# Four selective-scan layers over 2-D feature maps, four scan directions each

A Trainium2 kernel in Tile, and a series of changes to it. Each change is traced through the code, then its result is given.

The kernel runs four layers over eight 48 by 48 images, taken as four pairs. For each pair `prologue` normalises, projects, convolves and stores the projections in the DRAM tiles `xd` and `xb`. `run` then walks units of `Chunk` or `Edge` through loads on `nc.sync`, exponentials on ScalarE, scans, and sums accumulated in PSUM by TensorE, and `epilogue` reads `yd` and finishes the pair. The generators of the next and the finished pair are stepped between units, so the order in which Python traces them fixes which read follows which write, and dependencies between traced accesses supply the waits. The last layer scans only the two ends of each sequence, and a runtime test of `faded` repeats it in full when the decays have not reached zero.

## The inputs

The reference program's inputs, by name, type and shape:

~~~text
x: float32 [8, 48, 48, 96]
L0_conv_in_proj_w: float32 [384, 96]
L0_conv_conv_w: float32 [192, 1, 3, 3]
L0_conv_conv_b: float32 [192]
L0_conv_x_proj_weight: float32 [4, 38, 192]
L0_conv_dt_projs_weight: float32 [4, 192, 6]
L0_conv_dt_projs_bias: float32 [4, 192]
L0_conv_A_logs: float32 [768, 16]
L0_conv_Ds: float32 [768]
L0_conv_out_norm_w: float32 [192]
L0_conv_out_norm_b: float32 [192]
L0_conv_out_proj_w: float32 [96, 192]
L1_conv_in_proj_w: float32 [384, 96]
L1_conv_conv_w: float32 [192, 1, 3, 3]
L1_conv_conv_b: float32 [192]
L1_conv_x_proj_w: float32 [4, 48, 192]
L1_conv_dt_proj_w: float32 [4, 192, 16]
L1_conv_dt_proj_b: float32 [4, 192]
L1_conv_A_logs: float32 [768, 16]
L1_conv_Ds: float32 [768]
L1_conv_ln_gamma: float32 [192]
L1_conv_ln_beta: float32 [192]
L1_conv_out_proj_w: float32 [96, 192]
L2_conv_in_proj_w: float32 [384, 96]
L2_conv_conv_w: float32 [192, 1, 3, 3]
L2_conv_conv_b: float32 [192]
L2_conv_x_proj_w: float32 [4, 38, 192]
L2_conv_dt_proj_w: float32 [4, 192, 6]
L2_conv_dt_proj_b: float32 [4, 192]
L2_conv_A_logs: float32 [768, 16]
L2_conv_Ds: float32 [768]
L2_conv_out_norm_g: float32 [192]
L2_conv_out_norm_b: float32 [192]
L2_conv_out_proj_w: float32 [96, 192]
L3_conv_in_proj_w: float32 [96, 384]
L3_conv_conv_w: float32 [192, 1, 3, 3]
L3_conv_conv_b: float32 [192]
L3_conv_x_proj_w: float32 [192, 38]
L3_conv_dt_proj_w: float32 [6, 192]
L3_conv_dt_proj_b: float32 [192]
L3_conv_A_log: float32 [192, 16]
L3_conv_D_skip: float32 [192]
L3_conv_out_proj_w: float32 [192, 96]
L3_conv_ln_g: float32 [192]
L3_conv_ln_b: float32 [192]
~~~

## The kernel

This version passes the check below. Parts that the changes do not touch are left out, as marked.

~~~python
from contextlib import ExitStack
import concourse.bass as bass
import concourse.tile as tile
from concourse import mybir
from concourse._compat import with_exitstack
F32 = mybir.dt.float32
BF16 = mybir.dt.bfloat16
AF = mybir.ActivationFunctionType
ALU = mybir.AluOpType
ENGINES = (
    mybir.EngineType.PE, mybir.EngineType.DVE, mybir.EngineType.Activation,
    mybir.EngineType.Pool, mybir.EngineType.SP,
)
P = 128
NB, H, W, DM = 8, 48, 48, 96
L = H * W
DIN = 192
NS = 16
NLAYER = 4
NPAIR = NB // 2
RANKS = (6, 16, 6, 6)
GROUP = 3
GN_EPS = 1e-5
LN_EPS = 1e-5
DECAY_EPS = 1e-12
LOG_ZERO = -104.0
EDGE = 4 * W
QUAD = 4
PAIRED = NS // 2
ROWS = 10
CHUNKS = [(r * W, min(ROWS, H - r) * W) for r in range(0, H, ROWS)]
NCH = len(CHUNKS)
BANK = 512
SCAN = 16 * W
SCANS = [(s, min(SCAN, L - s)) for s in range(0, L, SCAN)]
EROWS = 3
ECHUNKS = [(r * W, min(EROWS, H - r) * W) for r in range(0, H, EROWS)]
C_CONVW, C_CONVB, C_DTB, C_ALOG, C_D, C_G, C_B = 0, 9, 10, 14, 78, 82, 83
NPAR = 84
def nx(rank):
    return 2 * rank + 4 * NS
def weight_columns(rank):
    o, at = {}, 0
    for name, n in (
        ("inw", 2 * DIN),
        ("xp", 2 * 2 * nx(rank)),
        ("dtw", 4 * DIN),
        ("outw", 2 * DM),
        ("par", 2 * NPAR),
    ):
        o[name] = (at, at + n)
        at += n
    return o, at
@with_exitstack
def ss2d_layers_kernel(ctx: ExitStack, tc: tile.TileContext, x_in, consts, weights, out):
    nc = tc.nc
    cpool = ctx.enter_context(tc.tile_pool(name="const", bufs=1))
    wpool = ctx.enter_context(tc.tile_pool(name="w", bufs=2))
    dpool = ctx.enter_context(tc.tile_pool(name="diag", bufs=1))
    upool = ctx.enter_context(tc.tile_pool(name="u", bufs=4))
    ddpool = ctx.enter_context(tc.tile_pool(name="dd", bufs=2))
    ypool = ctx.enter_context(tc.tile_pool(name="y", bufs=1))
    rpool = ctx.enter_context(tc.tile_pool(name="brow", bufs=2))
    cbpool = ctx.enter_context(tc.tile_pool(name="cb", bufs=9))
    bbpool = ctx.enter_context(tc.tile_pool(name="bb", bufs=3))
    apool = ctx.enter_context(tc.tile_pool(name="da", bufs=4))
    capool = ctx.enter_context(tc.tile_pool(name="carry", bufs=2))
    gnpool = ctx.enter_context(tc.tile_pool(name="gn", bufs=3))
    tmp = ctx.enter_context(tc.tile_pool(name="tmp", bufs=3))
    sm1 = ctx.enter_context(tc.tile_pool(name="sm1", bufs=1))
    sm2 = ctx.enter_context(tc.tile_pool(name="sm2", bufs=2))
    dram = ctx.enter_context(tc.tile_pool(name="dram", bufs=2, space=bass.MemoryType.DRAM))
    pacc = ctx.enter_context(tc.tile_pool(name="pacc", bufs=1, space=bass.MemoryType.PSUM))
    pb = ctx.enter_context(tc.tile_pool(name="pb", bufs=2, space=bass.MemoryType.PSUM))
    psum = ctx.enter_context(tc.tile_pool(name="psum", bufs=2, space=bass.MemoryType.PSUM))
    nc.scalar.preload_act_table_set("natural_log_exp_and_others")
    cst = cpool.tile([P, 2 * P + DM], F32, name="cst")
# ... lines 78 to 81 left out
    ones = cpool.tile([P, 1], F32, name="ones")
    nc.gpsimd.memset(ones, 1.0)
    minus = cpool.tile([P, 1], F32, name="minus")
    nc.gpsimd.memset(minus, -1.0)
    ln_eps = cpool.tile([P, 1], F32, name="ln_eps")
    nc.gpsimd.memset(ln_eps, LN_EPS)
    gn_eps = cpool.tile([P, 1], F32, name="gn_eps")
    nc.gpsimd.memset(gn_eps, GN_EPS)
    faded = cpool.tile([P, NPAIR * 12], F32, name="faded")
    decay_eps = cpool.tile([P, 1], F32, name="decay_eps")
    nc.gpsimd.memset(decay_eps, DECAY_EPS)
    PARTS = 3
    NR = PARTS * NS
    pick = cpool.tile([2 * NR, 2, NS], BF16, name="pick")
    sel = cpool.tile([P, 2, NS], F32, name="sel")
    for b in range(2):
        nc.vector.tensor_reduce(
            sel[:, b, :],
            ident[:, NR * b : NR * b + NR].rearrange("p (k n) -> p n k", k=PARTS),
            mybir.AxisListType.X,
            ALU.add,
        )
    nc.vector.tensor_copy(pick, sel[: 2 * NR])
    less = cst[:, P : 2 * P]
    unit = cpool.tile([P, 64], BF16, name="unit")
    nc.gpsimd.memset(unit, 0.0)
    nc.gpsimd.memset(unit[0:1], 1.0)
    unit_row = cpool.tile([P, 1], BF16, name="unit_row")
    nc.gpsimd.memset(unit_row, 1.0)
    twin = cpool.tile([P, 64], F32, name="twin")
    nc.vector.tensor_add(twin, ident[:, 0:64], ident[:, 64:P])
    mine = cpool.tile([P, 2], F32, name="mine")
    nc.vector.tensor_reduce(
        mine, ident.rearrange("p (b q) -> p b q", b=2), mybir.AxisListType.X, ALU.add
    )
    off = cpool.tile([P, P], F32, name="off")
    nc.scalar.activation(off, mean_w, AF.Copy, scale=-1.0)
    off_2 = cpool.tile([P, 2, P], F32, name="off_2")
    off_22 = cpool.tile([P, P], F32, name="off_22")
    for b in range(2):
        nc.scalar.activation(off_2[:, b, :], off, AF.Copy, scale=mine[:, b : b + 1])
        nc.scalar.copy(off_22[:, 64 * b : 64 * b + 64], off_2[:, b, 0:64])
    centre = cpool.tile([P, P], F32, name="centre")
    nc.vector.tensor_add(centre, ident, off)
    centre_22 = cpool.tile([P, P], F32, name="centre_22")
    nc.vector.tensor_add(centre_22, ident, off_22)
    nc.scalar.activation(less, ident, AF.Copy, scale=-1.0)
    minus_group = cpool.tile([DM, DM], F32, name="minus_group")
    nc.scalar.activation(minus_group, group_w, AF.Copy, scale=-1.0)
    class Layer:
        def __init__(self, l):
            self.l = l
            self.rank = r = RANKS[l]
            self.nx = nx(r)
            cols, n = weight_columns(r)
            wt = wpool.tile([P, n], F32, name=f"w_{l}", tag="w")
            nc.sync.dma_start(wt, weights[l])
            part = {k: wt[:, a:b] for k, (a, b) in cols.items()}
            self.inw = part["inw"][0:DM]
            self.xp = part["xp"].rearrange("p (t f m) -> p t f m", t=2, f=2)
            self.dtw = part["dtw"].rearrange("p (k d) -> p k d", k=4)
            self.outw = part["outw"].rearrange("p (t c) -> p t c", t=2)
            self.par = part["par"].rearrange("p (t c) -> p t c", t=2)
            self.diag = None
        def derive(self):
            l = self.l
            self.outw_2 = wpool.tile([P, 2, DM], F32, name=f"outw2_{l}", tag="outw2")
# ... lines 149 to 153 left out
            self.a = wpool.tile([P, 2, 4 * NS], F32, name=f"a_{l}", tag="a")
# ... lines 155 to 157 left out
            self.a2 = wpool.tile([P, 2, 2, 4, PAIRED], F32, name=f"a2_{l}", tag="a2")
# ... lines 159 to 167 left out
            self.amax = wpool.tile([P, 2, 4], F32, name=f"amax_{l}", tag="amax")
# ... lines 169 to 172 left out
            self.dsum = wpool.tile([P, 2], F32, name=f"dsum_{l}", tag="dsum")
# ... lines 174 to 177 left out
            self.skip = wpool.tile([P, 2, P], F32, name=f"skip_{l}", tag="skip")
# ... lines 179 to 182 left out
            self.diag = dpool.tile([P, 2, 9, P], F32, name=f"diag_{self.l}", tag="diag")
# ... lines 184 to 191 left out
        def column(self, t, c):
            return self.par[:, int(t == 2), c : c + 1]
# ... lines 194 to 196 left out
    def x_store(l, p):
        if (l, p) not in xs:
            xs[l, p] = dram.tile([2, DM, L], F32, name=f"xs_{l}_{p}", tag=f"xs{p}")
        return xs[l, p]
    def silu(o, i, **kw):
        with tc.issue_after(nc.scalar.activation(o, i, AF.Silu, **kw).ins):
            nc.scalar.preload_act_table_set("natural_log_exp_and_others")
    def bank():
        return psum.tile([P, BANK], F32, name="ps", tag="ps")
    def ends(z):
        return z.rearrange("... (a m) -> ... a m", m=EDGE)[..., 0 : L // EDGE : L // EDGE - 1, :]
    place = {"tiles": 3}
    GATED, READY = "gated", "ready"
    def prologue(l, p, short=False, first=False):
        ly = layers[l]
        gn = gnpool.tile([DM, 2, 2], F32, name=f"gn_{l}_{p}", tag="gn")
        xd = dram.tile([2, 2, ly.nx, L], F32, name=f"xd_{l}_{p}", tag=f"xd{ly.rank}")
        xb = dram.tile([2, 2, PARTS, 2, NS, L], BF16, name=f"xb_{l}_{p}", tag="xb")
        u = [None, None, None]
        state[l, p] = {"gn": gn, "xd": xd, "xb": xb, "u": u}
        src = x_store(l, p)
        def padded(name):
            pad = tmp.tile([P, H + 2, W + 2], F32, name=name, tag="tmp")
            nc.gpsimd.memset(pad[:, 0 : H + 2 : H + 1, :], 0.0)
            nc.gpsimd.memset(pad[:, 1 : H + 1, 0 : W + 2 : W + 1], 0.0)
            return pad
        def convolve(pad, t):
            while place["tiles"] < t and not first:
                yield GATED
            u[t] = upool.tile([P, L], F32, name=f"u_{l}_{p}_{t}", tag="u")
            for c0, m in CHUNKS:
                r0, nr = c0 // W, m // W
                ps = bank()
                for j in range(9):
                    dy, dx = divmod(j, 3)
                    nc.tensor.matmul(
                        ps[:, :m],
                        ly.diag[:, int(t == 2), j, :],
                        pad[:, r0 + dy : r0 + dy + nr, dx : dx + W],
                        start=(j == 0),
                        stop=(j == 8),
                    )
                    yield True
                nc.scalar.activation(
                    u[t][:, c0 : c0 + m], ps[:, :m], AF.Identity, bias=ly.column(t, C_CONVB)
                )
                yield
            silu(u[t], u[t])
            yield
        if ly.diag is None:
            for _ in range(4):
                yield
            yield from ly.derive()
        pad2 = padded(f"pad2_{l}_{p}")
        for b in range(2):
            x = tmp.tile([DM, L], F32, name=f"x_{l}_{p}_{b}", tag="tmp")
            if l == 0:
                loaded = []
                def load(c0, m):
                    ld = sm2.tile([P, 4, DM], F32, name="ld", tag="ld")
                    nc.sync.dma_start(
                        ld[: m // 4],
                        x_in[2 * p + b, c0 : c0 + m, :].rearrange("(q j) c -> q j c", j=4),
                    )
                    loaded.append(ld)
# ... lines 262 to 265 left out
                for i, (c0, m) in enumerate(CHUNKS):
                    q, ld = m // 4, loaded[i]
                    ps = bank()
                    for j in range(4):
                        nc.tensor.transpose(
                            ps[0:DM, j * q : (j + 1) * q], ld[:q, j, :], ident[:q, :q]
                        )
                    yield True
                    nc.scalar.copy(
                        x[:, c0 : c0 + m].rearrange("c (q j) -> c j q", j=4),
                        ps[0:DM, :m].rearrange("c (j q) -> c j q", j=4),
                    )
                    if i + 2 < NCH:
                        load(*CHUNKS[i + 2])
                    yield
            for c0, m in CHUNKS:
                piece = slice(c0, c0 + m)
                if l == 0:
                    nc.sync.dma_start(src[b, :, piece], x[:, piece])
                else:
                    nc.sync.dma_start(x[:, piece], src[b, :, piece])
                yield
            for _ in range(2):
                yield
            st = sm1.tile([DM, NCH, 6], F32, name="st", tag="st")
            for i, (c0, m) in enumerate(CHUNKS):
                nc.vector.bn_stats(st[:, i, :], x[:, c0 : c0 + m])
                if i % 2 == 1:
                    yield
            mv = sm1.tile([DM, 2], F32, name="mv", tag="mv")
# ... lines 296 to 300 left out
            mg = sm1.tile([DM, 1], F32, name="mg", tag="mg")
            nc.scalar.copy(mg, ps[0:DM, 0:1])
            dv = sm1.tile([DM, 1], F32, name="dv", tag="dv")
# ... lines 304 to 310 left out
            nc.scalar.activation(scale, ps[0:DM, 0:1], AF.Ln, bias=gn_eps[0:DM])
            nc.scalar.activation(scale, scale, AF.Exp, scale=-0.5)
            nc.scalar.activation(shift, mg, AF.Copy, scale=scale)
            nc.scalar.activation(x, x, AF.Identity, bias=shift, scale=scale)
            yield
            pad = padded(f"pad_{l}_{p}_{b}")
            q0 = 64 * b
            for c0, m in CHUNKS:
                r0, nr = c0 // W, m // W
                rows = slice(1 + r0, 1 + r0 + nr)
                ps = bank()
                nc.tensor.matmul(
                    ps[:, :m], ly.inw[:, 0:P], x[:, c0 : c0 + m], start=True, stop=True
                )
                yield True
                nc.scalar.copy(
                    pad[:, rows, 1 : W + 1], ps[:, :m].rearrange("p (r w) -> p r w", w=W)
                )
                yield
                ps = bank()
                nc.tensor.matmul(
                    ps[q0 : q0 + 64, :m], ly.inw[:, P:DIN], x[:, c0 : c0 + m], start=True, stop=True
                )
                yield True
# ... lines 335 to 341 left out
        yield from convolve(pad2, 2)
        def later(i, held, f, *args):
            steps.setdefault(i, []).append((held, f, args))
        def parts_of(o, ph, b, src, dst, rows, m):
            got = {}
            def fetch():
                got["raw"] = raw = sm1.tile([P, L // 4], F32, name="raw", tag="raw")
                for d in range(2):
                    nc.sync.dma_start(raw[rows * d : rows * d + rows, :m], src(d))
            def part_0():
                got["parts"] = parts = sm1.tile([P, PARTS, L // 4], BF16, name="parts", tag="parts")
                nc.scalar.copy(parts[: 2 * rows, 0, :m], got["raw"][: 2 * rows, :m])
            def rest_0():
                raw, at = got["raw"], slice(0, 2 * rows)
                nc.gpsimd.tensor_sub(raw[at, :m], raw[at, :m], got["parts"][at, 0, :m])
            def part_1():
                nc.scalar.copy(got["parts"][: 2 * rows, 1, :m], got["raw"][: 2 * rows, :m])
            def part_2():
                parts, at = got["parts"], slice(0, 2 * rows)
                nc.gpsimd.tensor_sub(parts[at, 2, :m], got["raw"][at, :m], parts[at, 1, :m])
            def store():
                for d in range(2):
                    nc.sync.dma_start(dst(d), got["parts"][rows * d : rows * d + rows, :, :m])
            for i, f in ((0, fetch), (3, part_0), (4, rest_0), (7, part_1), (8, part_2), (11, store)):
                later(o + i, False, f)
        def project(ps, ph, b, half, z, o):
            q = slice(64 * b, 64 * b + 64)
            w = ly.xp[:, 0, ph, :] if half == 0 else ly.xp[q, 1, ph, :]
            z = z(u[b]) if half == 0 else z(u[2])[q]
            nc.tensor.matmul(ps[: ly.nx, o], w, z, start=(half == 0), stop=(half == 1))
        def x_projection(i, ph, b):
            o, got = 15 * i, {}
            def put(ps, c0, m):
                if "xt" not in got:
                    got["xt"] = tmp.tile([ly.nx, L], F32, name=f"xt_{l}_{p}_{ph}_{b}", tag="tmp")
                xt, r0, nr = got["xt"], c0 // W, m // W
                if ph == 0:
                    nc.scalar.copy(xt[:, c0 : c0 + m], ps[: ly.nx, :m])
                else:
                    nc.scalar.copy(
                        xt.rearrange("p (w h) -> p h w", h=H)[:, r0 : r0 + nr, :],
                        ps[: ly.nx, :m].rearrange("p (r w) -> p r w", w=W),
                    )
            def mul(half, c0, m):
                if half == 0:
                    got["ps"] = bank()
                project(got["ps"], ph, b, half, lambda z: z[:, c0 : c0 + m], slice(0, m))
            for j, (c0, m) in enumerate(CHUNKS):
                later(o + 3 * j, True, mul, 0, c0, m)
                later(o + 3 * j + 1, True, mul, 1, c0, m)
                later(o + 3 * j + 2, False, lambda *a: put(got["ps"], *a), c0, m)
            def store(c0, m):
                nc.sync.dma_start(xd[ph, b, :, c0 : c0 + m], got["xt"][:, c0 : c0 + m])
            for j, (c0, m) in enumerate(CHUNKS):
                later(o + 3 * j + 3 if ph == 0 else o + 14 + j // 2, False, store, c0, m)
            row = 2 * ly.rank
            parts_of(
                o + 24, ph, b,
                lambda d: xd[ph, b, row + 2 * NS * d : row + 2 * NS * d + NS, :].rearrange(
                    "n (q m) -> (n q) m", q=4
                ),
                lambda d: xb[ph, b, :, d].rearrange("k n (q m) -> (n q) k m", q=4),
                4 * NS, L // 4,
            )
        def x_projection_of_ends(i, ph, b):
            o, got = 9 * i, {}
            def mul():
                got["ps"] = ps = bank()
                for e in range(2):
                    def end(z):
                        if ph == 0:
                            return z[:, e * (L - EDGE) : e * (L - EDGE) + EDGE]
                        w0 = e * (W - EDGE // H)
                        return z.rearrange("p (h w) -> p w h", w=W)[:, w0 : w0 + EDGE // H, :]
                    for half in range(2):
                        project(ps, ph, b, half, end, slice(e * EDGE, e * EDGE + EDGE))
            def put():
                xt = tmp.tile([ly.nx, 2 * EDGE], F32, name=f"xe_{l}_{p}_{ph}_{b}", tag="tmp")
                nc.scalar.copy(xt, got["ps"][: ly.nx, : 2 * EDGE])
                nc.sync.dma_start(
                    ends(xd[ph, b]), xt.rearrange("n (e m) -> n e m", e=2)
                )
# ... lines 424 to 426 left out
            def end(d):
                return slice(0, EDGE) if d == 0 else slice(L - EDGE, L)
# ... lines 429 to 434 left out
        def x_projections(*which):
            for i, (ph, b) in enumerate(which):
                (x_projection_of_ends if short else x_projection)(i, ph, b)
            for i in range(max(steps) + 1):
                held = False
                for holds, f, args in steps.get(i, ()):
                    f(*args)
                    held = held or holds
                yield held
            steps.clear()
# ... lines 445 to 453 left out
    HALF = SCAN // 2
    def load_dt(c):
        r = layers[c.l].rank
        c.dts = sm1.tile([64, SCAN], F32, name="dts", tag="dts")
        for b in c.batches:
            q0 = 32 * b if c.t == 2 else 0
            nc.sync.dma_start(
                c.dts[q0 : q0 + r, : c.m],
                state[c.l, c.p]["xd"][c.ph, b, c.d * r : (c.d + 1) * r, c.c0 : c.c0 + c.m],
            )
    def prepare(c):
        l, p, t, ph, d = c.l, c.p, c.t, c.ph, c.d
        ly, s = layers[l], state[l, p]
        k, r = ph + 2 * d, ly.rank
        dl = ddpool.tile([P, 2, SCAN], F32, name="dl", tag="dl")[:, :, : c.m]
        du = ddpool.tile([P, 2, SCAN], F32, name="du", tag="du")[:, :, : c.m]
        c.dl, c.du = ([z[:, 0], z[:, 1]] for z in (dl, du))
        u = s["u"][t]
        if ph == 1:
            u = u.rearrange("p (h w) -> p w h", w=W)
        if c.dts is None:
            load_dt(c)
        dts = c.dts
        for z in range(0, c.m, HALF):
# ... lines 478 to 489 left out
            yield
            e, w1, lg, x = du[:, 0, at], du[:, 1, at], dl[:, 0, at], dl[:, 1, at]
            bias = ly.column(t, C_DTB + k)
            nc.scalar.activation(e, v, AF.Abs, bias=bias)
            nc.scalar.activation(x, v, AF.Relu, bias=bias)
            nc.scalar.activation(e, e, AF.Exp, scale=-1.0)
            yield
            nc.scalar.activation(lg, e, AF.Ln, bias=ones)
            nc.scalar.activation(w1, e, AF.Identity, bias=ones)
            yield
            v = bank()[:, :m]
            for g in range(2):
                nc.tensor.matmul(
                    v[64 * g : 64 * g + 64], unit, unit_row.to_broadcast([P, m]),
                    start=True, stop=False,
                )
            for w, z1 in ((less, w1), (ident, e), (ident, lg), (ident, x)):
                for g in range(2):
                    half = slice(64 * g, 64 * g + 64)
                    nc.tensor.matmul(v[half], w[:, half], z1, start=False, stop=(z1 is x))
                if z1 is e or z1 is x:
                    yield
            def times_u(o):
                if ph == 0:
                    nc.vector.tensor_mul(o, v, u[:, c.c0 + z : c.c0 + z + m])
                    return
                r0 = (c.c0 + z) // H
                nc.vector.tensor_mul(
                    o.rearrange("p (w h) -> p w h", h=H),
                    v.rearrange("p (w h) -> p w h", h=H),
                    u[:, r0 : r0 + m // H, :],
                )
            if isinstance(c, Edge):
                nc.scalar.copy(c.dl[0], v)
                times_u(c.du[0])
                c.sum_up()
                c.ready = True
                yield
                return
            for g in range(2):
                for h in range(2):
                    nc.scalar.copy(dl[64 * h : 64 * h + 64, g, at], v[64 * g : 64 * g + 64])
            if z + m == c.m:
                if l == NLAYER - 1:
                    c.sum_up()
                c.ready = True
            yield
            times_u(du[:, 0, at])
            yield
            for h in (1, 0):
                nc.scalar.copy(du[64 * h : 64 * h + 64, 1, at], du[64:P, 0, at])
            nc.scalar.copy(du[64:P, 0, at], du[0:64, 0, at])
            if z + m < c.m:
                yield
    def pieces(m):
        return [(z, min(BANK, m - z)) for z in range(0, m, BANK)]
    def spread_rows(o, rows, batches, states):
        for h, (b, n) in enumerate(zip(batches, states)):
            nc.tensor.matmul(
                o[64 * h : 64 * h + 64], pick[:, b, n : n + 1].to_broadcast([2 * NR, 64]), rows,
                start=True, stop=True,
            )
    late_act, late_sums, late_stores = [], [], []
    def store_some(n):
        for _ in range(min(n, len(late_stores))):
            o, z, at = late_stores.pop(0)
            nc.sync.dma_start(o[:, at], z[:, at])
    def collected():
        some = bool(late_sums)
        while late_sums:
            late_sums.pop(0)()
        return some
    def catch_up():
        while late_act:
            nc.scalar.copy(*late_act.pop(0))
    class Chunk:
        def __init__(self, l, p, t, ph, d, i, group, turned):
            self.l, self.p, self.t, self.ph, self.d, self.group = l, p, t, ph, d, group
            self.c0, self.m = SCANS[i if d == 0 else len(SCANS) - 1 - i]
            self.first, self.last = i == 0, i == len(SCANS) - 1
            self.turned, self.turns = turned, self.last and d == 0
            self.batches = range(2) if t == 2 else (t,)
            self.brow = self.acc = self.dts = None
            self.ready = False
            self.cb, self.da, self.rq, self.b = {}, {}, {}, {}
        def sum_up(self):
            for g, f in enumerate(self.dl):
                f = f if self.d == 0 else f[:, ::-1]
                nc.vector.tensor_tensor_scan(
                    f, ones.to_broadcast([P, self.m]), f,
                    0.0 if self.first else self.group["sum", g], ALU.mult, ALU.add,
                )
                self.group["sum", g] = z = capool.tile([P, 1], F32, name="sum", tag=f"sum{g}")
                nc.scalar.copy(z, f[:, self.m - 1 : self.m])
        def pooled(self, n):
            return n in (2, 4, 7, 9, 12, 15) and self.l < NLAYER - 1
        def states(self, n):
            return n // 2, n // 2 + PAIRED
        def fetch(self, o, first, n):
            xd = state[self.l, self.p]["xd"]
            b = n % 2 if self.t == 2 else self.t
            for h, i in enumerate(self.states(n)):
                row = 2 * layers[self.l].rank + 2 * NS * self.d + first + i
                nc.sync.dma_start(
                    o[64 * h : 64 * h + 64, : self.m],
                    xd[self.ph, b, row : row + 1, self.c0 : self.c0 + self.m].to_broadcast(
                        [64, self.m]
                    ),
                )
        def load_b(self, n):
            if not self.pooled(n):
                return
            self.b[n] = b = bbpool.tile([P, SCAN], F32, name="bb", tag="bb")
            self.fetch(b, 0, n)
        def weigh(self, n):
            if self.pooled(n):
                b = self.b[n][:, : self.m]
                nc.gpsimd.tensor_mul(b, b, self.du[n % 2])
        def load_rows(self):
            if self.brow is not None:
                return
            self.brow = rpool.tile([2 * NR, SCAN], BF16, name="brow", tag="brow")
            for j, b in enumerate(range(2) if self.t == 2 else (self.t, self.t)):
                nc.sync.dma_start(
                    self.brow[NR * j : NR * j + NR, : self.m],
                    state[self.l, self.p]["xb"][
                        self.ph, b, :, self.d, :, self.c0 : self.c0 + self.m
                    ],
                )
        def load(self, n):
            if n == 0:
                self.load_rows()
            self.cb[n] = cb = cbpool.tile([P, SCAN], F32, name="cb", tag="cb")
            self.fetch(cb, NS, n)
        def decay(self, n):
            if not self.pooled(n):
                self.exp(n, apool.tile([P, SCAN], F32, name="da", tag="da"))
        def exp(self, n, da):
            self.da[n] = da = da[:, : self.m]
            k, i = self.ph + 2 * self.d, n // 2
            nc.scalar.activation(
                da, self.dl[n % 2], AF.Exp,
                scale=layers[self.l].a2[:, int(self.t == 2), n % 2, k, i : i + 1],
            )
        def spread(self, n):
            if self.l == NLAYER - 1:
                self.rq[n] = rq = bbpool.tile([P, SCAN], F32, name="rq", tag="bb")[:, : self.m]
                nc.scalar.activation(rq, self.da[n], AF.Ln, bias=decay_eps)
                nc.scalar.activation(rq, rq, AF.Exp, scale=-1.0)
            if self.pooled(n):
                self.exp(n, pb.tile([P, 2 * BANK], F32, name="b", tag="b"))
                return
            self.b[n] = b = pb.tile([P, 2 * BANK], F32, name="b", tag="b")
# ... lines 643 to 670 left out
        def halves(self, z):
            return z.rearrange("p (a m) -> p a m", a=2)
        def y_part(self, y):
            if self.ph == 0:
                return self.halves(y[:, self.c0 : self.c0 + self.m])
            w0, nw = self.c0 // H, self.m // H
            return y.rearrange("p (h w) -> p w h", w=W)[:, w0 : w0 + nw, :].rearrange(
                "p (a w) h -> p a w h", a=2
            )
        def begin_sum(self):
# ... lines 681 to 684 left out
            self.acc = pacc.tile([P, 2, BANK], F32, name="acc", tag="acc")
# ... lines 686 to 713 left out
        def collect(self):
            l, p, t, s = self.l, self.p, self.t, state[self.l, self.p]
            if self.ph == self.d == 0 and self.first:
                s["y", t] = ypool.tile([P, L], F32, name=f"y_{l}_{p}_{t}", tag="y")
            acc = self.acc[:, :, : self.m // 2]
            if self.ph == 1:
                acc = acc.rearrange("p a (w h) -> p a w h", h=H)
            nc.scalar.copy(self.y_part(s["y", t]), acc)
            if self.ph == self.d == 1 and self.last:
                if t == 0:
                    s["yd"] = dram.tile([3, P, L], F32, name=f"yd_{l}_{p}", tag="yd")
                for z in range(0, L, SCAN // 2):
                    late_stores.append((s["yd"][t], s["y", t], slice(z, z + SCAN // 2)))
                if t == 2:
                    store_some(NS)
    class Edge:
        def __init__(self, l, p, t, ph, d):
            self.l, self.p, self.t, self.ph, self.d = l, p, t, ph, d
            self.c0, self.m = 0 if d == 0 else L - EDGE, EDGE
            self.at = slice(self.c0, self.c0 + EDGE)
            self.first, self.last = ph == d == 0, ph == d == 1
            self.batches = range(2) if t == 2 else (t,)
            self.brow = self.acc = self.dts = None
            self.ready = False
            self.cb, self.da, self.rq, self.b = {}, {}, {}, {}
        def sum_up(self):
            f = self.dl[0] if self.d == 0 else self.dl[0][:, ::-1]
            nc.vector.tensor_tensor_scan(
                f, ones.to_broadcast([P, EDGE]), f, 0.0, ALU.mult, ALU.add
            )
            i, k = 12 * self.p + groups.index((self.t, self.ph, self.d)), self.ph + 2 * self.d
            nc.vector.tensor_scalar(
                faded[:, i : i + 1], f[:, EDGE - 1 : EDGE],
                layers[self.l].amax[:, int(self.t == 2), k : k + 1],
                LOG_ZERO, ALU.mult, ALU.is_le,
            )
        @staticmethod
        def quad(z, pitch=EDGE):
            return z[:, : QUAD * pitch].rearrange("p (n m) -> p n m", n=QUAD)[:, :, :EDGE]
        def load_b(self, i):
            pass
        weigh = load_b
        def load(self, i):
            s = state[self.l, self.p]
            if i == 0:
                self.brow = rpool.tile([2 * NR, SCAN], BF16, name="brow", tag="brow")
                for j, b in enumerate(range(2) if self.t == 2 else (self.t, self.t)):
                    nc.sync.dma_start(
                        self.brow[NR * j : NR * j + NR, :EDGE],
                        s["xb"][self.ph, b, :, self.d, :, self.at],
                    )
            row = 2 * layers[self.l].rank + 2 * NS * self.d + NS + QUAD * i
            cb = cbpool.tile([P, SCAN], F32, name="cb", tag="cb")
            self.cb[i] = cb = self.quad(cb)
            for b in self.batches:
                o = cb[64 * b : 64 * b + 64] if self.t == 2 else cb
                rows = s["xd"][self.ph, b, row : row + QUAD, self.at]
                nc.sync.dma_start(
                    o, rows.unsqueeze(0).to_broadcast([64 if self.t == 2 else P, QUAD, EDGE])
                )
        def decay(self, i):
            self.da[i] = da = self.quad(apool.tile([P, SCAN], F32, name="da", tag="da"))
            for j in range(QUAD):
                n = (self.ph + 2 * self.d) * NS + QUAD * i + j
                nc.scalar.activation(
                    da[:, j, :], self.dl[0], AF.Exp,
                    scale=layers[self.l].a[:, int(self.t == 2), n : n + 1],
                )
        def spread(self, i):
            self.rq[i] = rq = self.quad(bbpool.tile([P, SCAN], F32, name="rq", tag="bb"))
            nc.scalar.activation(rq, self.da[i], AF.Ln, bias=decay_eps)
            nc.scalar.activation(rq, rq, AF.Exp, scale=-1.0)
            b = pb.tile([P, 2 * BANK], F32, name="b", tag="b")
            self.b[i] = b = self.quad(b, 2 * BANK // QUAD)
            for j in range(QUAD):
                spread_rows(
                    b[:, j, :], self.brow[:, :EDGE],
                    range(2) if self.t == 2 else (0, 0), [QUAD * i + j] * 2,
                )
# ... lines 793 to 804 left out
        def add_up(self, i):
            if i == 0:
                self.acc = pacc.tile([P, 2 * BANK], F32, name="acc", tag="acc")
            c = self.cb.pop(i)
            for j in range(QUAD):
                nc.tensor.matmul(
                    self.acc[:, :EDGE], ident, c[:, j, :],
                    start=(i == j == 0), stop=(QUAD * i + j == NS - 1),
                )
            if QUAD * i + QUAD == NS:
                late_sums.append(self.collect)
        def collect(self):
            l, p, t, s = self.l, self.p, self.t, state[self.l, self.p]
            if self.first:
                s["y", t] = ypool.tile([P, L], F32, name=f"y_{l}_{p}_{t}", tag="y")
# ... lines 820 to 831 left out
            if self.last:
                if t == 0:
                    s["yd"] = dram.tile([3, P, L], F32, name=f"yd_{l}_{p}", tag="yd")
                nc.sync.dma_start(s["yd"][t], y)
    def epilogue(l, p):
# ... lines 837 to 839 left out
        EM = EROWS * W
        def half(b):
            return slice(64 * b, 64 * b + 64)
        def over_channels(ps, z, own, own_2, tiles):
            for t in tiles:
                if t < 2:
                    nc.tensor.matmul(ps[:, t, :], own, z[:, t, :], start=True, stop=False)
                    nc.tensor.matmul(ps[:, t, :], off_2[:, t, :], z[:, 2, :], start=False, stop=True)
                    continue
                for b in range(2):
                    o = ps[half(b), 2, :]
                    nc.tensor.matmul(o, off[:, 0:64], z[:, b, :], start=True, stop=False)
                    nc.tensor.matmul(o, own_2[:, half(b)], z[:, 2, :], start=False, stop=True)
        def three():
            return bank()[:, : 3 * EM].rearrange("p (t m) -> p t m", t=3)
        loaded = {}
        def load(i):
            at = slice(ECHUNKS[i][0], sum(ECHUNKS[i]))
            x = sm2.tile([DM, 2, EM], F32, name="ex", tag="ex")
            nc.sync.dma_start(x, src[:, :, at].rearrange("b c m -> c b m"))
            y = sm2.tile([P, 3, EM], F32, name="ey", tag="ey")
            nc.sync.dma_start(y, yd[:, :, at].rearrange("t p m -> p t m"))
            loaded[i] = x, y
        for _ in range(4):
            yield
        load(0)
        for _ in range(3):
            yield
        for i, (c0, m) in enumerate(ECHUNKS):
            at = slice(c0, c0 + m)
            x, y = loaded.pop(i)
            ps = three()
            over_channels(ps, y, centre, centre_22, (0, 1))
            yield True
            over_channels(ps, y, centre, centre_22, (2,))
            xn = sm1.tile([DM, 2, EM], F32, name="exn", tag="exn")
# ... lines 876 to 881 left out
            yc = sm1.tile([P, 3, EM], F32, name="eyc", tag="eyc")
# ... lines 883 to 944 left out
            st = sm2.tile([P, 4, DM], F32, name="eo", tag="ld")
# ... lines 946 to 953 left out
    def drain(g):
        for _ in g:
            pass
    def step(g):
        next(g, None)
    class Side:
        def __init__(self, g=(), total=1):
            self.g, self.total, self.made, self.held = iter(g), total, 0, False
    def side_step(*sides):
        for s in sorted(sides, key=lambda s: (not s.held, s.made / s.total)):
            got = next(s.g, s)
            s.held = got is True
            if got is not s and got is not GATED:
                s.made += 1
                return True
        return False
    marks = []
    def mark():
        marks.append(len(tc._region_blocks()[0].instructions))
    def keep_order(a, b):
        last = {}
        info = mybir.DependencyInfo(mybir.DependencyClass.NoSync, mybir.DependencyReason.DATA)
        for i in tc._region_blocks()[0].instructions[a:b]:
            if i.engine in ENGINES:
                if i.engine in last:
                    tc.add_manual_dep(i, last[i.engine], info, reason="order")
                last[i.engine] = i.name
    groups = [(t, ph, d) for t in range(3) for ph in range(2) for d in range(2)]
    LAG = 2
    LOADS, DECAYS = 3, 2
    def run(pairs, short):
        def units():
            for l, p in pairs:
                for gi, (t, ph, d) in enumerate(groups):
# ... lines 988 to 993 left out
                    for i in range(len(SCANS)):
                        c = Chunk(l, p, t, ph, d, i, group, c if d == 1 and i == 0 else None)
                        for n in range(NS):
                            yield (l, p, (gi * len(SCANS) + i) * NS + n), c, n
        def begin(l, p, first=False):
            if l not in layers:
                layers[l] = Layer(l)
            return prologue(l, p, l in short, first)
        todo = list(units())
        def rest_of_sum(k):
            before = todo[k - 1][1] if k > 0 else None
            if isinstance(before, Chunk) and (k == len(todo) or todo[k][1] is not before):
                before.add_up(NS)
        def get_ready(k):
            def early(ahead, what):
                for i in range(0 if k == 0 else k + ahead, min(k + ahead + 1, len(todo))):
                    getattr(todo[i][1], what)(todo[i][2])
# ... lines 1011 to 1014 left out
            if k < len(todo):
                (l, p, _), c, n = todo[k]
                if n == 0 and c.first and l not in short:
                    c.group["carry"] = capool.tile([P, NS], F32, name="carry", tag="carry")
# ... lines 1019 to 1033 left out
        for k, ((l, p, unit), c, n) in enumerate(todo):
            at = pairs.index((l, p))
            following = pairs[at + 1] if at + 1 < len(pairs) else None
            if l in short and unit == 0:
                mark()
            per = NS // QUAD if l in short else NS
            all_units = len(groups) * (per if l in short else len(SCANS) * per)
            place["tiles"] = 3 * unit // all_units
            store_some(1)
            if done:
                behind, done = Side(epilogue(*done), 199), None
            if unit == LAG and following:
                ahead = Side(begin(*following), 311)
            if k == 0:
                coming_to = 1
                coming = prepare(chunks[coming_to])
            if n == max(0, per - 1 - DECAYS):
                while coming_to < len(chunks) and not chunks[coming_to].ready:
                    next(coming)
            if n == 6 and coming_to < len(chunks):
                z = chunks[coming_to]
                if (z.l, z.p) == (l, p):
                    z.load_rows()
            if n == 10 and coming_to + 1 < len(chunks):
                z = chunks[coming_to + 1]
                if (z.l, z.p) == (l, p):
                    load_dt(z)
# ... lines 1061 to 1071 left out
            def beside():
                step(coming)
                for _ in range(10 if l in short else 0 if ends else 1):
                    side_step(rest) or side_step(behind, ahead)
# ... lines 1076 to 1078 left out
            if k >= LAG:
# ... lines 1080 to 1084 left out
                if k > LAG and todo[k - LAG - 1][0][:2] != (bl, bp):
                    done = todo[k - LAG - 1][0][:2]
            if not (busy and l not in short):
                beside()
        for i in range(len(todo) - LAG, len(todo)):
            collected()
            rest_of_sum(i)
            todo[i][1].add_up(todo[i][2])
            catch_up()
        collected()
        rest_of_sum(len(todo))
        collected()
        drain(epilogue(*pairs[-1]))
    last = NLAYER - 1
    run([(l, p) for l in range(NLAYER) for p in range(NPAIR)], (last,))
    keep_order(*marks[:2])
    every = sm1.tile([P, 1], F32, name="every", tag="every")
    nc.vector.tensor_reduce(every, faded, mybir.AxisListType.X, ALU.min)
    ps = bank()
    nc.tensor.matmul(ps[0:1, 0:1], every, ones, start=True, stop=True)
    again = sm1.tile([1, 1], mybir.dt.int32, name="again", tag="again")
    nc.vector.tensor_scalar(again, ps[0:1, 0:1], P - 0.5, None, ALU.is_lt)
    with tc.If(nc.values_load(again, min_val=0, max_val=1) > 0):
        run([(last, p) for p in range(NPAIR)], ())
_KEYS = {
# ... lines 1110 to 1132 left out
    def both(a):
        return np.stack([a[:P], np.concatenate([a[P:], a[P:]])], axis=1)
# ... lines 1135 to 1160 left out
def kernel(**inputs):
# ... lines 1162 to 1175 left out
    args = {
        n: nc.dram_tensor(n, a.shape, mybir.dt.from_np(a.dtype), kind="ExternalInput").ap()
        for n, a in arrays.items()
    }
    out = nc.dram_tensor("out_dram", (NB, L, DM), F32, kind="ExternalOutput").ap()
# ... lines 1181 to 1188 left out
~~~

## The check

Each version is built for the chip and then run in the instruction-level simulator with its race detector on. The run must end, and the outputs must be finite and agree with the reference within bounds. A version can fail by a data race (a PSUM bank conflict among them), a semaphore race, a deadlock, NaN or inf, wrong values, a read of memory that it has not written, or a refusal by the build. The simulator fills memory that was never written with NaN and refuses most reads of bytes that still belong to an earlier tile. Tile gives a tile its slot at its first write; tiles of one tag take their slots in the order in which the code first writes them, while other ready work may be reordered; a deadlock over slots is found when the kernel is built.

## Change 1, to the kernel above

~~~diff
--- before.py
+++ after.py
@@ -396,7 +396,7 @@
                 later(o + 3 * j + 3 if ph == 0 else o + 14 + j // 2, False, store, c0, m)
             row = 2 * ly.rank
             parts_of(
-                o + 24, ph, b,
+                o + 19, ph, b,
                 lambda d: xd[ph, b, row + 2 * NS * d : row + 2 * NS * d + NS, :].rearrange(
                     "n (q m) -> (n q) m", q=4
                 ),
@@ -724,8 +724,6 @@
                     s["yd"] = dram.tile([3, P, L], F32, name=f"yd_{l}_{p}", tag="yd")
                 for z in range(0, L, SCAN // 2):
                     late_stores.append((s["yd"][t], s["y", t], slice(z, z + SCAN // 2)))
-                if t == 2:
-                    store_some(NS)
     class Edge:
         def __init__(self, l, p, t, ph, d):
             self.l, self.p, self.t, self.ph, self.d = l, p, t, ph, d
@@ -860,8 +858,6 @@
             y = sm2.tile([P, 3, EM], F32, name="ey", tag="ey")
             nc.sync.dma_start(y, yd[:, :, at].rearrange("t p m -> p t m"))
             loaded[i] = x, y
-        for _ in range(4):
-            yield
         load(0)
         for _ in range(3):
             yield
@@ -1039,11 +1035,11 @@
             per = NS // QUAD if l in short else NS
             all_units = len(groups) * (per if l in short else len(SCANS) * per)
             place["tiles"] = 3 * unit // all_units
-            store_some(1)
+            store_some(NS if done else 1)
             if done:
-                behind, done = Side(epilogue(*done), 199), None
+                behind, done = Side(epilogue(*done), 195), None
             if unit == LAG and following:
-                ahead = Side(begin(*following), 311)
+                ahead = Side(begin(*following), 300)
             if k == 0:
                 coming_to = 1
                 coming = prepare(chunks[coming_to])
@@ -1094,6 +1090,7 @@
         collected()
         rest_of_sum(len(todo))
         collected()
+        store_some(NS)
         drain(epilogue(*pairs[-1]))
     last = NLAYER - 1
     run([(l, p) for l in range(NLAYER) for p in range(NPAIR)], (last,))
~~~

The change fetches rows in `parts_of` five steps earlier, drops four idle yields from `epilogue`, retunes the `Side` totals, and moves the full flush of `late_stores` from `collect` to `run`. Two things are to be checked: whether every piece of `yd` is queued and stored before `load(0)` reads it, and whether `fetch` at `o + 19` follows every `xd` store it reads.

`Chunk.collect` appends six pieces of 384 columns per `t` to `late_stores`. `done` is set at the foot of the pass whose `todo[k - LAG]` is the next pair's first unit. That unit is also where `rest_of_sum` closes the pair's last chunk, because `todo[k][1] is not before`; the closed sum then waits for the next `collected()`.

The following pass opens with `store_some(NS if done else 1)`, when the pieces of `t == 2` are not yet queued, and makes `behind`. Only further down does `collect` queue them and `beside()` step the epilogue. Without the idle yields its opening step traces `load(0)`, which reads columns 0 to 144 of all three planes of `yd`. Planes 0 and 1 left one piece per pass long before. Plane 2 has no store traced, and the next `store_some` belongs to a later pass.

`fetch` at `o + 19` follows the last `xt` store, `o + 15` for `ph == 0` and `o + 16` for `ph == 1`, so that place holds. Plane 2 of `yd` is read unwritten, which the simulator fills with NaN.

Verdict: it produces NaN or inf.

Result: the version produced NaN or inf.

~~~text
NonfiniteError: yd_0_0_4621 has 18432 nan elements, 33.33333333333333%
~~~

## Change 2, to the kernel above

~~~diff
--- before.py
+++ after.py
@@ -396,7 +396,7 @@
                 later(o + 3 * j + 3 if ph == 0 else o + 14 + j // 2, False, store, c0, m)
             row = 2 * ly.rank
             parts_of(
-                o + 24, ph, b,
+                o + 19, ph, b,
                 lambda d: xd[ph, b, row + 2 * NS * d : row + 2 * NS * d + NS, :].rearrange(
                     "n (q m) -> (n q) m", q=4
                 ),
@@ -860,8 +860,6 @@
             y = sm2.tile([P, 3, EM], F32, name="ey", tag="ey")
             nc.sync.dma_start(y, yd[:, :, at].rearrange("t p m -> p t m"))
             loaded[i] = x, y
-        for _ in range(4):
-            yield
         load(0)
         for _ in range(3):
             yield
@@ -1041,9 +1039,9 @@
             place["tiles"] = 3 * unit // all_units
             store_some(1)
             if done:
-                behind, done = Side(epilogue(*done), 199), None
+                behind, done = Side(epilogue(*done), 195), None
             if unit == LAG and following:
-                ahead = Side(begin(*following), 311)
+                ahead = Side(begin(*following), 300)
             if k == 0:
                 coming_to = 1
                 coming = prepare(chunks[coming_to])
~~~

The change starts `parts_of` five steps earlier in `x_projection`, removes the four idle yields ahead of `load(0)` in `epilogue`, and lowers two `Side` totals. Two things are to be checked: whether the `xd` rows that `fetch` reads are all stored by step `o + 19`, and whether the last `collect` of a pair has issued its `yd` stores before `load(0)` is traced.

For projection `i` the five `put` calls run at `o + 2` to `o + 14`, three steps apart. The stores follow at `o + 3 * j + 3` for `ph == 0`, ending at `o + 15`, and at `o + 14 + j // 2` for `ph == 1`, ending at `o + 16`. `fetch` is now at `o + 19`, so every row it reads has a traced store and the dependency on `xd` makes it wait. The rest of `parts_of` ends with `store` at `o + 30`. The next projection fetches `raw` at `o + 34`, after `part_2` read it at `o + 27`, so the single slots suffice.

`collect` for `t == 2` queues six pieces and calls `store_some(NS)` in the same call. Pieces of `t` 0 and 1 left one per pass, with 192 units in each `t`, so six is all the queue holds and 16 covers it. `done` is set where the next pair's first unit is summed; the `Side` is made a pass later, and the printed call of `beside()` stands at the foot of that pass, below its sums; the pass's `collected()`, which runs the last `collect`, is among the lines left out above it. The three planes of `yd` are stored before `load(0)` is traced.

Verdict: it passes the check.

Result: the version passed the check.

## Change 3, on top of change 2

~~~diff
--- before.py
+++ after.py
@@ -278,14 +278,10 @@
                     if i + 2 < NCH:
                         load(*CHUNKS[i + 2])
                     yield
-            for c0, m in CHUNKS:
-                piece = slice(c0, c0 + m)
-                if l == 0:
-                    nc.sync.dma_start(src[b, :, piece], x[:, piece])
-                else:
-                    nc.sync.dma_start(x[:, piece], src[b, :, piece])
-                yield
-            for _ in range(2):
+                nc.sync.dma_start(src[b], x)
+            else:
+                nc.sync.dma_start(x, src[b])
+            for _ in range(4):
                 yield
             st = sm1.tile([DM, NCH, 6], F32, name="st", tag="st")
             for i, (c0, m) in enumerate(CHUNKS):
@@ -390,10 +386,7 @@
                 later(o + 3 * j, True, mul, 0, c0, m)
                 later(o + 3 * j + 1, True, mul, 1, c0, m)
                 later(o + 3 * j + 2, False, lambda *a: put(got["ps"], *a), c0, m)
-            def store(c0, m):
-                nc.sync.dma_start(xd[ph, b, :, c0 : c0 + m], got["xt"][:, c0 : c0 + m])
-            for j, (c0, m) in enumerate(CHUNKS):
-                later(o + 3 * j + 3 if ph == 0 else o + 14 + j // 2, False, store, c0, m)
+            later(o + 15, False, lambda: nc.sync.dma_start(xd[ph, b], got["xt"]))
             row = 2 * ly.rank
             parts_of(
                 o + 19, ph, b,
@@ -549,11 +542,7 @@
                 o[64 * h : 64 * h + 64], pick[:, b, n : n + 1].to_broadcast([2 * NR, 64]), rows,
                 start=True, stop=True,
             )
-    late_act, late_sums, late_stores = [], [], []
-    def store_some(n):
-        for _ in range(min(n, len(late_stores))):
-            o, z, at = late_stores.pop(0)
-            nc.sync.dma_start(o[:, at], z[:, at])
+    late_act, late_sums = [], []
     def collected():
         some = bool(late_sums)
         while late_sums:
@@ -722,10 +711,7 @@
             if self.ph == self.d == 1 and self.last:
                 if t == 0:
                     s["yd"] = dram.tile([3, P, L], F32, name=f"yd_{l}_{p}", tag="yd")
-                for z in range(0, L, SCAN // 2):
-                    late_stores.append((s["yd"][t], s["y", t], slice(z, z + SCAN // 2)))
-                if t == 2:
-                    store_some(NS)
+                nc.sync.dma_start(s["yd"][t], s["y", t])
     class Edge:
         def __init__(self, l, p, t, ph, d):
             self.l, self.p, self.t, self.ph, self.d = l, p, t, ph, d
@@ -1037,7 +1023,6 @@
             per = NS // QUAD if l in short else NS
             all_units = len(groups) * (per if l in short else len(SCANS) * per)
             place["tiles"] = 3 * unit // all_units
-            store_some(1)
             if done:
                 behind, done = Side(epilogue(*done), 195), None
             if unit == LAG and following:
@@ -1048,10 +1033,6 @@
             if n == max(0, per - 1 - DECAYS):
                 while coming_to < len(chunks) and not chunks[coming_to].ready:
                     next(coming)
-            if n == 6 and coming_to < len(chunks):
-                z = chunks[coming_to]
-                if (z.l, z.p) == (l, p):
-                    z.load_rows()
             if n == 10 and coming_to + 1 < len(chunks):
                 z = chunks[coming_to + 1]
                 if (z.l, z.p) == (l, p):
~~~

The change merges the piecewise transfers of `x`, `xt` and `y` into single DMAs, deletes `late_stores` and `store_some`, and leaves `load_rows` to be called only from `load`. Two things are to be checked: whether all five `put` calls precede the `xd` store at `o + 15`, and whether each `y` tile's store is traced before the next tile first writes the one `ypool` slot.

The `put` calls of one projection run at `o + 3 * j + 2`, that is `o + 2` to `o + 14`. For `ph == 1` each one scatters its rows along the whole length of `xt`, so the tile is whole only after the fifth. The single `dma_start(xd[ph, b], got["xt"])` sits at `o + 15`, one step behind it, and `fetch` reads `xd` at `o + 19`. For both values of `ph` the whole tile is written, then stored, then read.

`collect` fills `y` with `nc.scalar.copy` and, at `self.ph == self.d == 1 and self.last`, issues one DMA of all 2304 columns in that same call. The next `y` tile is first written by a later `collect`, that of the following `t`'s first chunk. The one `ypool` slot therefore waits for a DMA already traced, and nothing that this DMA needs waits for the new tile.

`load` with `n == 0` still calls `load_rows`, so `brow` exists for each chunk. The `x` transfer is one DMA over all of `x`, traced ahead of `bn_stats`.

Verdict: it passes the check.

Result: the version passed the check.

## Change 4, to the kernel above

This one passes the check and is taken as given; a later change starts from it.

~~~diff
--- before.py
+++ after.py
@@ -102,12 +102,6 @@
             ALU.add,
         )
     nc.vector.tensor_copy(pick, sel[: 2 * NR])
-    less = cst[:, P : 2 * P]
-    unit = cpool.tile([P, 64], BF16, name="unit")
-    nc.gpsimd.memset(unit, 0.0)
-    nc.gpsimd.memset(unit[0:1], 1.0)
-    unit_row = cpool.tile([P, 1], BF16, name="unit_row")
-    nc.gpsimd.memset(unit_row, 1.0)
     twin = cpool.tile([P, 64], F32, name="twin")
     nc.vector.tensor_add(twin, ident[:, 0:64], ident[:, 64:P])
     mine = cpool.tile([P, 2], F32, name="mine")
@@ -125,7 +119,6 @@
     nc.vector.tensor_add(centre, ident, off)
     centre_22 = cpool.tile([P, P], F32, name="centre_22")
     nc.vector.tensor_add(centre_22, ident, off_22)
-    nc.scalar.activation(less, ident, AF.Copy, scale=-1.0)
     minus_group = cpool.tile([DM, DM], F32, name="minus_group")
     nc.scalar.activation(minus_group, group_w, AF.Copy, scale=-1.0)
     class Layer:
@@ -207,6 +200,7 @@
         return z.rearrange("... (a m) -> ... a m", m=EDGE)[..., 0 : L // EDGE : L // EDGE - 1, :]
     place = {"tiles": 3}
     GATED, READY = "gated", "ready"
+    halves_of = [slice(64 * g, 64 * g + 64) for g in range(2)]
     def prologue(l, p, short=False, first=False):
         ly = layers[l]
         gn = gnpool.tile([DM, 2, 2], F32, name=f"gn_{l}_{p}", tag="gn")
@@ -319,9 +313,10 @@
                 r0, nr = c0 // W, m // W
                 rows = slice(1 + r0, 1 + r0 + nr)
                 ps = bank()
-                nc.tensor.matmul(
-                    ps[:, :m], ly.inw[:, 0:P], x[:, c0 : c0 + m], start=True, stop=True
-                )
+                for half in halves_of:
+                    nc.tensor.matmul(
+                        ps[half, :m], ly.inw[:, half], x[:, c0 : c0 + m], start=True, stop=True
+                    )
                 yield True
                 nc.scalar.copy(
                     pad[:, rows, 1 : W + 1], ps[:, :m].rearrange("p (r w) -> p r w", w=W)
@@ -461,6 +456,10 @@
                 c.dts[q0 : q0 + r, : c.m],
                 state[c.l, c.p]["xd"][c.ph, b, c.d * r : (c.d + 1) * r, c.c0 : c.c0 + c.m],
             )
+    def to_twins(z, at, v):
+        for g in range(2):
+            for h in range(2):
+                nc.scalar.copy(z[64 * h : 64 * h + 64, g, at], v[64 * g : 64 * g + 64])
     def prepare(c):
         l, p, t, ph, d = c.l, c.p, c.t, c.ph, c.d
         ly, s = layers[l], state[l, p]
@@ -496,18 +495,16 @@
             yield
             nc.scalar.activation(lg, e, AF.Ln, bias=ones)
             nc.scalar.activation(w1, e, AF.Identity, bias=ones)
+            nc.scalar.activation(w1, w1, AF.Identity, bias=ones, scale=-1.0)
             yield
             v = bank()[:, :m]
-            for g in range(2):
-                nc.tensor.matmul(
-                    v[64 * g : 64 * g + 64], unit, unit_row.to_broadcast([P, m]),
-                    start=True, stop=False,
-                )
-            for w, z1 in ((less, w1), (ident, e), (ident, lg), (ident, x)):
+            for i, z1 in enumerate((e, w1, lg, x)):
                 for g in range(2):
                     half = slice(64 * g, 64 * g + 64)
-                    nc.tensor.matmul(v[half], w[:, half], z1, start=False, stop=(z1 is x))
-                if z1 is e or z1 is x:
+                    nc.tensor.matmul(
+                        v[half], ident[:, half], z1, start=(i == 0), stop=(i == 3)
+                    )
+                if i % 2 == 1:
                     yield
             def times_u(o):
                 if ph == 0:
@@ -526,21 +523,16 @@
                 c.ready = True
                 yield
                 return
-            for g in range(2):
-                for h in range(2):
-                    nc.scalar.copy(dl[64 * h : 64 * h + 64, g, at], v[64 * g : 64 * g + 64])
+            to_twins(dl, at, v)
             if z + m == c.m:
                 if l == NLAYER - 1:
                     c.sum_up()
                 c.ready = True
-            yield
-            times_u(du[:, 0, at])
-            yield
-            for h in (1, 0):
-                nc.scalar.copy(du[64 * h : 64 * h + 64, 1, at], du[64:P, 0, at])
-            nc.scalar.copy(du[64:P, 0, at], du[0:64, 0, at])
-            if z + m < c.m:
                 yield
+            times_u(v)
+            yield
+            to_twins(du, at, v)
+            yield
     def pieces(m):
         return [(z, min(BANK, m - z)) for z in range(0, m, BANK)]
     def spread_rows(o, rows, batches, states):
@@ -582,7 +574,7 @@
                 self.group["sum", g] = z = capool.tile([P, 1], F32, name="sum", tag=f"sum{g}")
                 nc.scalar.copy(z, f[:, self.m - 1 : self.m])
         def pooled(self, n):
-            return n in (2, 4, 7, 9, 12, 15) and self.l < NLAYER - 1
+            return n in (2, 5, 7, 10, 13, 15) and self.l < NLAYER - 1
         def states(self, n):
             return n // 2, n // 2 + PAIRED
         def fetch(self, o, first, n):
@@ -605,20 +597,15 @@
             if self.pooled(n):
                 b = self.b[n][:, : self.m]
                 nc.gpsimd.tensor_mul(b, b, self.du[n % 2])
-        def load_rows(self):
-            if self.brow is not None:
-                return
-            self.brow = rpool.tile([2 * NR, SCAN], BF16, name="brow", tag="brow")
-            for j, b in enumerate(range(2) if self.t == 2 else (self.t, self.t)):
-                nc.sync.dma_start(
-                    self.brow[NR * j : NR * j + NR, : self.m],
-                    state[self.l, self.p]["xb"][
-                        self.ph, b, :, self.d, :, self.c0 : self.c0 + self.m
-                    ],
-                )
         def load(self, n):
+            s, m, at = state[self.l, self.p], self.m, slice(self.c0, self.c0 + self.m)
             if n == 0:
-                self.load_rows()
+                self.brow = rpool.tile([2 * NR, SCAN], BF16, name="brow", tag="brow")
+                for j, b in enumerate(range(2) if self.t == 2 else (self.t, self.t)):
+                    nc.sync.dma_start(
+                        self.brow[NR * j : NR * j + NR, :m],
+                        s["xb"][self.ph, b, :, self.d, :, at],
+                    )
             self.cb[n] = cb = cbpool.tile([P, SCAN], F32, name="cb", tag="cb")
             self.fetch(cb, NS, n)
         def decay(self, n):
@@ -1050,10 +1037,6 @@
             if n == max(0, per - 1 - DECAYS):
                 while coming_to < len(chunks) and not chunks[coming_to].ready:
                     next(coming)
-            if n == 6 and coming_to < len(chunks):
-                z = chunks[coming_to]
-                if (z.l, z.p) == (l, p):
-                    z.load_rows()
             if n == 10 and coming_to + 1 < len(chunks):
                 z = chunks[coming_to + 1]
                 if (z.l, z.p) == (l, p):
~~~

## Change 5, on top of change 3

~~~diff
--- before.py
+++ after.py
@@ -125,7 +125,6 @@
     nc.vector.tensor_add(centre, ident, off)
     centre_22 = cpool.tile([P, P], F32, name="centre_22")
     nc.vector.tensor_add(centre_22, ident, off_22)
-    nc.scalar.activation(less, ident, AF.Copy, scale=-1.0)
     minus_group = cpool.tile([DM, DM], F32, name="minus_group")
     nc.scalar.activation(minus_group, group_w, AF.Copy, scale=-1.0)
     class Layer:
@@ -1033,6 +1032,10 @@
             if n == max(0, per - 1 - DECAYS):
                 while coming_to < len(chunks) and not chunks[coming_to].ready:
                     next(coming)
+            if n == 6 and coming_to < len(chunks):
+                z = chunks[coming_to]
+                if (z.l, z.p) == (l, p):
+                    z.load_rows()
             if n == 10 and coming_to + 1 < len(chunks):
                 z = chunks[coming_to + 1]
                 if (z.l, z.p) == (l, p):
~~~

The change removes the scalar activation that writes `less` from `ident`, and makes `run` call `load_rows` for the coming chunk at `n == 6`. Two things are to be checked: whether the `xb` rows are stored and a `brow` slot is available when `load_rows` runs early, and whether `less` holds the matrix that the matmul with `w1` in `prepare` needs.

`load_rows` returns when `self.brow is not None`, so the call at `n == 6` takes over the DMAs that `load` would issue at `n == 0`. It is limited to a chunk of the same layer and pair, and `rpool` has two slots, one for the current chunk and one for the coming chunk. The lines change when `brow` is filled, not what it holds.

`less` is `cst[:, P : 2 * P]`. The removed `nc.scalar.activation(less, ident, AF.Copy, scale=-1.0)` was the printed line that made it the negative identity. `cst` is `2 * P + DM` columns wide, the widths of `ident`, `mean_w` and `group_w`, so these columns now keep the averaging matrix `mean_w`.

`prepare` adds five terms in PSUM: a one from `unit`, `less` times `w1`, then `e`, `lg` and `x`. With `w1` equal to 1 + e and a negative identity, the first three cancel to a rounding residue and softplus remains. With the averaging matrix nothing is subtracted: one, `e` and a mean of `w1` are added instead. Every step size is finite but too large by at least one, in all layers, and the decays and `du` made from it are wrong.

Verdict: it gives wrong values.

Result: the version gave wrong values.

~~~text
output 0 (8, 48, 48, 96): relative error 4.233e-01 (under 2e-2 is asked for); farthest at (0, 0, 24, 40): 2.944552421569824 for -6.55577278137207
~~~

## Change 6, on top of change 4

~~~diff
--- before.py
+++ after.py
@@ -223,13 +223,14 @@
                 ps = bank()
                 for j in range(9):
                     dy, dx = divmod(j, 3)
-                    nc.tensor.matmul(
-                        ps[:, :m],
-                        ly.diag[:, int(t == 2), j, :],
-                        pad[:, r0 + dy : r0 + dy + nr, dx : dx + W],
-                        start=(j == 0),
-                        stop=(j == 8),
-                    )
+                    for half in halves_of:
+                        nc.tensor.matmul(
+                            ps[half, :m],
+                            ly.diag[:, int(t == 2), j, half],
+                            pad[:, r0 + dy : r0 + dy + nr, dx : dx + W],
+                            start=(j == 0),
+                            stop=(j == 8),
+                        )
                     yield True
                 nc.scalar.activation(
                     u[t][:, c0 : c0 + m], ps[:, :m], AF.Identity, bias=ly.column(t, C_CONVB)
@@ -847,8 +848,6 @@
             y = sm2.tile([P, 3, EM], F32, name="ey", tag="ey")
             nc.sync.dma_start(y, yd[:, :, at].rearrange("t p m -> p t m"))
             loaded[i] = x, y
-        for _ in range(4):
-            yield
         load(0)
         for _ in range(3):
             yield
~~~

The change splits each matmul of `convolve` into two 64-partition halves and removes the four idle yields before `load(0)` in `epilogue`. Two things are to be checked: whether `start=(j == 0)` on one half of `ps` leaves the other half's accumulation intact, and whether all `yd` stores of the finished pair are traced before `load(0)` reads `yd`.

`ps` is one tile of 512 fp32 columns, a single 2 KiB bank, and `m` is at most 480. Each tap `j` now issues two matmuls: `ly.diag[:, int(t == 2), j, half]` has 64 columns, so its output covers partitions 0 to 63 or 64 to 127. The PSUM page of the Trainium skill says that a starting matmul clears the written-bits of its bank only on the 32-partition quadrants it writes. The start of the upper half therefore clears quadrants 2 and 3 and leaves 0 and 1 alone. Each half gets one start and eight accumulating taps, and the activation reads `ps` after all 18 matmuls.

`collect` queues six pieces for each `t`. `store_some(1)` empties those of `t` 0 and 1 in six passes out of 192 units, and for `t == 2` the call `store_some(NS)`, up to 16, follows the queueing inside `collect`. The finished pair's `Side` is made one pass after `done` is set, and the printed call of `beside()` stands at the foot of a pass, below its sums and below the left-out `collected()` that runs that `collect`. `load(0)`, now traced in the epilogue's opening step, reads planes whose stores are traced.

Verdict: it passes the check.

Result: the version passed the check.

## Change 7, to the kernel above

~~~diff
--- before.py
+++ after.py
@@ -390,13 +390,10 @@
                 later(o + 3 * j, True, mul, 0, c0, m)
                 later(o + 3 * j + 1, True, mul, 1, c0, m)
                 later(o + 3 * j + 2, False, lambda *a: put(got["ps"], *a), c0, m)
-            def store(c0, m):
-                nc.sync.dma_start(xd[ph, b, :, c0 : c0 + m], got["xt"][:, c0 : c0 + m])
-            for j, (c0, m) in enumerate(CHUNKS):
-                later(o + 3 * j + 3 if ph == 0 else o + 14 + j // 2, False, store, c0, m)
+            later(o + 15, False, lambda: nc.sync.dma_start(xd[ph, b], got["xt"]))
             row = 2 * ly.rank
             parts_of(
-                o + 24, ph, b,
+                o + 19, ph, b,
                 lambda d: xd[ph, b, row + 2 * NS * d : row + 2 * NS * d + NS, :].rearrange(
                     "n (q m) -> (n q) m", q=4
                 ),
@@ -461,6 +458,10 @@
                 c.dts[q0 : q0 + r, : c.m],
                 state[c.l, c.p]["xd"][c.ph, b, c.d * r : (c.d + 1) * r, c.c0 : c.c0 + c.m],
             )
+    def to_twins(z, at, v):
+        for g in range(2):
+            for h in range(2):
+                nc.scalar.copy(z[64 * h : 64 * h + 64, g, at], v[64 * g : 64 * g + 64])
     def prepare(c):
         l, p, t, ph, d = c.l, c.p, c.t, c.ph, c.d
         ly, s = layers[l], state[l, p]
~~~

The change replaces the piecewise stores of `xt` with one DMA at `o + 15`, starts `parts_of` at `o + 19`, and adds a helper `to_twins` that nothing shown calls. Two things are to be checked: whether every `put` into `xt` precedes that DMA for both values of `ph`, and whether `fetch` is traced after the `xd` rows it reads are stored.

The five `put` calls run at `o + 2`, `o + 5`, `o + 8`, `o + 11` and `o + 14`. For `ph == 0` each fills its own columns of `xt`; for `ph == 1` each writes through the rearranged view and touches columns all along the tile. The lambda at `o + 15` looks up `got["xt"]` when it runs, one step after the fifth `put`, so the single DMA carries a tile written over all 2304 columns in both cases.

`fetch` is at `o + 19`, four steps behind that DMA. The Trainium skill's DMA page says that sharing a queue does not order two DMAs and that the completion semaphore does; since the read of `xd` is traced after the write, the generated wait is on that completion. Further on, `part_2` reads `raw` at `o + 27` and `store` reads `parts` at `o + 30`. The next projection, 15 steps later, first writes them at `o + 34` and `o + 37`, so one slot each suffices.

`to_twins` is only defined. `collect`'s flush, the idle yields and the `Side` totals stay as printed.

Verdict: it passes the check.

Result: the version passed the check.

## Change 8, to the kernel above

~~~diff
--- before.py
+++ after.py
@@ -1039,21 +1039,16 @@
             per = NS // QUAD if l in short else NS
             all_units = len(groups) * (per if l in short else len(SCANS) * per)
             place["tiles"] = 3 * unit // all_units
-            store_some(1)
             if done:
-                behind, done = Side(epilogue(*done), 199), None
+                behind, done = Side(epilogue(*done), 195), None
             if unit == LAG and following:
-                ahead = Side(begin(*following), 311)
+                ahead = Side(begin(*following), 300)
             if k == 0:
                 coming_to = 1
                 coming = prepare(chunks[coming_to])
             if n == max(0, per - 1 - DECAYS):
                 while coming_to < len(chunks) and not chunks[coming_to].ready:
                     next(coming)
-            if n == 6 and coming_to < len(chunks):
-                z = chunks[coming_to]
-                if (z.l, z.p) == (l, p):
-                    z.load_rows()
             if n == 10 and coming_to + 1 < len(chunks):
                 z = chunks[coming_to + 1]
                 if (z.l, z.p) == (l, p):
~~~

The change removes the per-unit `store_some(1)` and the early `load_rows` from `run`, and lowers the two `Side` totals. Two things are to be checked: whether each `y` tile's pieces in `late_stores` are issued before the next `y` tile first writes the one `ypool` slot, and whether `store_some(NS)` in `collect` issues every piece of `yd` before `epilogue` reads it.

`ypool` has `bufs=1`. At the end of `t == 0`, `collect` appends six pieces of `y` to `late_stores`, and each piece is a pending read of that tile. With `store_some(1)` gone, the remaining call is `store_some(NS)` in the `collect` of `t == 2`'s last chunk, chunk 35 of the pair's 36.

The first `collect` of `t == 1`, at chunk 12, copies `acc` into a new `y` tile and needs the slot. That slot stays with the `y` of `t == 0` until its six stores run. While the copy waits, the one `acc` slot is not read out, so the next chunk's summing matmul waits for it. The work behind that copy stops, the three `bb` slots stay held, and `load_b`'s DMA on `nc.sync` waits for one. The stores that would free `y` come on `nc.sync` 23 chunks later in the code, behind such loads. The circle is closed.

At the second place lies another fault: three tiles queue 18 pieces and `store_some(NS)` issues 16, leaving columns 1536 to 2304 of plane 2 unstored. The slot circle stops the build before any such read.

Verdict: it deadlocks.

Result: the version deadlocked.

~~~text
DeadlockException: Deadlock detected!
Tile y_0_0_1_4936 (needed by I-4937, InstTensorCopy from kernel.py::721) is waiting for a slot of tag 'y' of pool 'y' (bufs=1); all of that tag's slots are held by y_0_0_0_1035.
Tile acc_4954 (needed by I-4955, InstMatmult from kernel.py::693) is waiting for a slot of tag 'acc' (without tag= or offset=, a tile's tag is its name) of pool 'pacc' (bufs=1); all of that tag's slots are held by acc_4626.
Tile bb_4961 (needed by I-4962, InstDMACopy from kernel.py::593) is waiting for a slot of tag 'bb' (without tag= or offset=, a tile's tag is its name) of pool 'bb' (bufs=3); all of that tag's slots are held by bb_4815, bb_4853, bb_4911.
If the tiles on a line above must be live at the same time, raise bufs= for their tag or give some of them another tag.
  line 1176, in kernel: with tile.TileContext(nc) as tc:
~~~
